# A change to a kernel

A Trainium2 kernel in raw Bass for eight cores. Each change is traced through the code before it is run; then its result is given, and at the end why.

## The inputs

From the reference program:

~~~python
kernel_name = 'mk_seq_preln_d1_jaxref_2048_46e308'
~~~

The reference program's inputs, by name, type and shape, before any split over the cores:

~~~text
L0_attn_x: float32 [4, 4096, 2048]
L0_attn_Wq: float32 [2048, 2048]
L0_attn_Wk: float32 [2048, 2048]
L0_attn_Wv: float32 [2048, 2048]
L0_attn_Wo: float32 [2048, 2048]
L0_attn_norm_w: float32 [2048]
L0_ffn_gate_w: float32 [8, 2048]
L0_ffn_w1: float32 [8, 1024, 2048]
L0_ffn_w2: float32 [8, 2048, 1024]
L0_ffn_w3: float32 [8, 1024, 2048]
L0_ffn_ws1: float32 [1024, 2048]
L0_ffn_ws2: float32 [2048, 1024]
L0_ffn_ws3: float32 [1024, 2048]
~~~

## The kernel

This version passes the check below. Parts that the changes do not touch are left out, as marked.

~~~python
from collections import deque
import numpy as np
import concourse.bass as bass
import concourse.mybir as mybir
from concourse.bass_utils import run_bass_kernel_spmd
from concourse.alu_op_type import AluOpType as OP
F32 = mybir.dt.float32
BF16 = mybir.dt.bfloat16
I32 = mybir.dt.int32
U32 = mybir.dt.uint32
AF = mybir.ActivationFunctionType
AX = mybir.AxisListType
D = 2048
# ... lines 14 to 16 left out
CAP = 640
NX = 8
SLOTS = NX * CAP
# ... lines 20 to 26 left out
BLOCKS += [(e, CAP // 128, [(0, 256), (256, CAP - 256)]) for e in range(NX)]
# ... lines 28 to 89 left out
for _e in range(NX):
# ... lines 91 to 111 left out
    return i if q == 0 else 3 + (q - 1) * 4 + i
def ln_tile(L):
    return (0, L) if L < 3 else (1 + (L - 3) // 4, (L - 3) % 4)
class Kernel:
    def __init__(self):
        nc = self.nc = bass.Bass("TRN2", target_bir_lowering=False)
        din = lambda n, s: nc.dram_tensor(n, s, F32, kind="ExternalInput").ap()
        self.x_own = din("x_own", [TOK, D])
        self.x_pre = din("x_pre", [PRE, D])
        self.wq_t = din("wq_t", [H, 128, D])
        self.wk_t = din("wk_t", [H, 128, D])
        self.wv_t = din("wv_t", [8, 128, 16 * 256])
        self.wo_t = din("wo_t", [16, 128, D])
        self.nw_t = din("nw_t", [128, 16])
        self.gw_t = din("gw_t", [128, 128])
        self.w1_t = din("w1_t", [9, 8, 128, D])
        self.w3_t = din("w3_t", [9, 8, 128, D])
        self.w2_t = din("w2_t", [9, 8, 128, D])
        self.out = nc.dram_tensor("out", [TOK, D], F32, kind="ExternalOutput").ap()
        dint = lambda n, s, dt: nc.dram_tensor(n, s, dt, kind="Internal").ap()
        self.y1d = dint("y1d", [TOK, D], F32)
        self.x2d = dint("x2d", [16, 128, D], BF16)
        self.xs = dint("xs", [SLOTS, D], BF16)
        self.eo = dint("eo", [SLOTS, D], BF16)
        self.wob = dint("wob", [16, 128, D], BF16)
        self.wcb = dint("wcb", [NCP, 128, D], BF16)
        at = lambda n, s, dt, o: nc.alloc_sbuf_tensor_at(n, s, dt, offset=SB0 + o)
        self.xT = [at("xT%d" % i, [128, 16, 512], BF16, i * 16384) for i in range(4)]
        self.wo = [at("wo%d" % i, [128, 4, D], BF16, i * 16384) for i in range(4)]
        self.ob = at("ob", [128, 16, TOK], BF16, 65536)
# ... lines 142 to 148 stand in the diff
        self.wk = [at("wk%d" % i, [128, D], BF16, 171008 + 4096 * i) for i in range(2)] + [self.wk3]
        self.wq = [at("wq%d" % i, [128, D], BF16, 179200 + 4096 * i) for i in range(2)] + [self.wq3]
        self.xn2 = [at("xn2_%d" % i, [128, D], BF16, 131072 + 4096 * i) for i in range(3)]
        self.y1 = [at("y1_%d" % i, [128, D], F32, 143360 + 8192 * i) for i in range(2)]
        self.x2T = at("x2T", [128, D], BF16, 159744)
        self.s0x = [at("s0x%d" % i, [128, 4, D], BF16, 172032 + 16384 * i) for i in range(2)]
        o = 187392
        self.th = at("th", [128, 512], BF16, o)
        self.ramp = at("ramp", [128, 128], F32, o)
        self.AB = at("AB", [128, 1040], F32, o + 1024)
        self.FW = at("FW", [128, 1040], F32, o + 5184)
        self.kd = at("kd", [128, 512], BF16, o + 9344)
        self.kT = at("kT", [128, 512], BF16, o + 10368)
        self.qt = [at("qt%d" % i, [128, 512], BF16, o + 11392 + 1024 * i) for i in range(2)]
        self.scb = at("scb", [128, 512], BF16, o + 13440)
        self.sq = at("sq", [128, 512], BF16, o + 14464)
        self.Sp = at("Sp", [128, 512], BF16, o + 15488)
        self.Tt = at("Tt", [128, 3, 128], F32, o + 16512)
        self.T = at("T", [128, 3, 128], F32, o + 18048)
        o = 206976
        self.iden = at("iden", [128, 128], BF16, o)
        self.mask = at("mask", [128, 128], BF16, o + 256)
        self.tri = at("tri", [128, 128], BF16, o + 512)
        self.ones = at("ones", [128, 128], BF16, o + 768)
        self.rst = at("rst", [128, 1040], BF16, o + 1024)
        self.nw = at("nw", [128, 16], F32, o + 3104)
        self.gw = at("gw", [128, 128], BF16, o + 3168)
        self.cst = at("cst", [128, 8], F32, o + 3424)
        self.iota8 = at("iota8", [128, 8], F32, o + 3456)
        self.G = at("G", [128, 2, 4], F32, o + 3488)
        self.ql = at("ql", [128, 2, 16], F32, o + 5088)
        self.st1 = at("st1", [128, 24], F32, o + 3584)
        self.st2 = at("st2", [128, 24], F32, o + 3712)
        self.mv2 = at("mv2", [128, 4], F32, o + 3808)
        self.lg = at("lg", [128, 8], F32, o + 3872)
        self.mx = at("mx", [128, 8], F32, o + 3904)
        self.ix = at("ix", [128, 8], U32, o + 3936)
        self.ex = at("ex", [128, 8], F32, o + 3968)
        self.rt = at("rt", [128, 16], F32, o + 4000)
        self.m12 = at("m12", [128, 2, 8], F32, o + 4064)
        self.mr = at("mr", [128, 2, 8], F32, o + 4128)
        self.sel = at("sel", [128, 8], BF16, o + 4192)
        self.cnt = at("cnt", [128, 8], F32, o + 4224)
        self.r8 = at("r8", [128, 8], F32, o + 4256)
        self.idx = at("idx", [128, 16, 2], I32, o + 4288)
        self.wts = at("wts", [128, 16, 2], F32, o + 4416)
        self.cov = at("cov", [128, 16, 8], F32, o + 4544)
        self.flag = at("flag", [128, 8], I32, o + 5056)
        self.Gs = at("Gs", [128, 2, 4], F32, o + 5216)
# ... lines 198 to 203 stand in the diff
        self.xst = [at("xst%d" % i, [128, D], BF16, 40960 + 4096 * i) for i in range(5)]
        self.gb = at("gb", [128, 8, CAP], BF16, 114688)
        self.eos = [at("eos%d" % i, [128, D], BF16, p) for i, p in enumerate((124928, 131072))]
        self.sil = [at("sil%d" % i, [128, 512], BF16, o + 1024 + 1024 * i) for i in range(2)]
        self.s3x = [at("s3x%d" % i, [128, 4, D], BF16, p) for i, p in enumerate((0, 40960))]
        self.g3 = [at("g3_%d" % i, [128, 8, 512], BF16, p) for i, p in enumerate((20480, 28672))]
        gg = [at("gg%d" % i, [128, D], BF16, p)
              for i, p in enumerate((16384, 36864, 57344, 114688, 118784, 61440))]
        self.gg = [gg[0:2], gg[2:4], gg[4:6]]
        self.acc = [self.y1[0], self.y1[1]]
        self.acc += [at("acc%d" % (2 + i), [128, D], F32, p)
                     for i, p in enumerate((172032, 180224, 188416, 196608, 0, 8192, 40960, 49152))]
        ring = [163840, 167936] + [65536 + 4096 * i for i in range(12)] + [135168, 139264, 159744]
        self.wr = [at("wr%d" % i, [128, D], BF16, p) for i, p in enumerate(ring)]
        self.fx = at("fx", [128, 4, D], BF16, 0)
        self.f13 = [at("f13_%d" % i, [128, D], BF16, 16384 + 4096 * i) for i in range(2)]
        self.f2 = [at("f2_%d" % i, [128, D], BF16, 24576 + 4096 * i) for i in range(8)]
        self.fg = at("fg", [128, 8, 512], BF16, 57344)
        self.fs = at("fs", [128, 512], BF16, 65536)
        self.fo = at("fo", [128, D], F32, 66560)
        self.ps = nc.alloc_psum_tensor("ps", [128, 8, 512], F32)
        self.CONSTS = [0.25, -0.5, EPS_LN, EPS_RMS]
        for i, val in enumerate(self.CONSTS):
            nc.const_aps.register(F32, float(val), self.cst[:, i:i + 1])
        sem = nc.alloc_semaphore
        self.d_cst = sem("d_cst")
        self.d_xp = [sem("d_xp%d" % i) for i in range(NSTG)]
        self.d_wk = [sem("d_wk%d" % i) for i in range(3)]
        self.d_wq = [sem("d_wq%d" % i) for i in range(3)]
        self.d_wv = [[sem("d_wv%d_%d" % (i, j)) for j in range(2)] for i in range(2)]
        self.d_cp = sem("d_cp")
        self.d_wo = [sem("d_wo%d" % i) for i in range(4)]
# ... lines 236 to 242 stand in the diff
        self.d_eo = [sem("d_eo%d" % i) for i in range(2)]
        self.d_acc = [sem("d_acc%d" % i) for i in range(NACC)]
        self.d_out = [sem("d_out%d" % i) for i in range(NACC)]
        self.d_gg = [sem("d_gg%d" % i) for i in range(3)]
        self.d_wr = [sem("d_wr%d" % i) for i in range(NRING)]
        self.p_iota = sem("p_iota")
        self.v_cst = sem("v_cst")
        self.v_tmp = sem("v_tmp")
        self.v_ag1 = sem("v_ag1")
        self.a_rs1 = sem("a_rs1")
        self.v_xn1 = sem("v_xn1")
        self.t_ln = sem("t_ln")
        self.a_ln = sem("a_ln")
        self.t_k = sem("t_k")
        self.t_q = sem("t_q")
        self.t_v = sem("t_v")
        self.t_kT = sem("t_kT")
        self.t_sc = sem("t_sc")
        self.t_u = sem("t_u")
        self.t_o = sem("t_o")
        self.t_ss = sem("t_ss")
        self.a_th1 = sem("a_th1")
        self.a_w = sem("a_w")
        self.a_kT = sem("a_kT")
        self.a_sp = sem("a_sp")
        self.a_thq = sem("a_thq")
        self.a_v = sem("a_v")
        self.a_sq = sem("a_sq")
        self.v_mask = sem("v_mask")
        self.v_f2 = sem("v_f2")
# ... lines 273 to 354 left out
    def pe_k(self, t, g):
# ... lines 356 to 363 left out
        ins.then_inc(self.t_k, 1)
# ... lines 365 to 489 left out
    def pe_program(self, t):
        t.wait_ge(self.v_cst, 1)
# ... lines 492 to 527 left out
            if before:
                self.pe_ss(t, g - 1)
            for L in tiles[1:2]:
                self.pe_ln(t, L)
            if after:
                for u in v_second(g):
                    self.pe_v(t, u)
        self.pe_wo(t, 0, 2, 0, 12)
        self.banks.extendleft([(6, (self.a_sq, 64)), (5, (self.v_T, t_count(NG - 1, 2))),
                               (4, (self.a_kT, NG)), (3, (self.v_mask, 64))])
        for n in range(16):
            for dg in range(4):
                self.pe_wo(t, n, dg, 12 if n == 0 and dg < 3 else 0)
                if (n, dg) == (0, 3):
                    self.pe_o(t, NG - 1)
                if (n, dg) == (1, 0):
                    self.pe_ss(t, NG - 1)
                if n == 0 and dg == 0:
                    t.wait_ge(self.d_cst, 32)
                if dg == 0 and n >= 2:
                    self.pe_gate(t, n - 2, self.take)
                if dg == 3 and n >= 2:
                    self.pe_rank(t, n - 2, self.take)
                if dg == 3 and n >= 1:
                    self.pe_x2(t, n - 1, self.take)
        self.pe_ffn(t)
        t.wait_ge(self.v_flag, 1)
        r = t.value_load(self.flag[0:1, 0:1])
        with t.If(r > CAP):
            self.pe_general(t)
# ... lines 558 to 564 stand in the diff
                    ins = t.transpose(self.pbf(b)[:, k * 128:(k + 1) * 128],
                                      self.xst[j][:, (8 * hf + k) * 128:(8 * hf + k + 1) * 128],
                                      self.iden[:, :])
            ins.then_inc(self.t_xg, 1)
    def pe_ffn(self, t):
        self.banks.appendleft((7, (self.a_rc, 2)))
        for b in range(NB):
            self.pe_hidden(t, b, BLOCKS[b][2])
            if b == 0:
                t.wait_ge(self.v_flag, 1)
                count = [t.value_load(self.rows[0:1, e:e + 1]) for e in range(NX)]
                one = t.to_reg(1)
                self.cols = [t.shape_register(e) for e in range(NX)]
                for e in range(NX):
                    width = t.value_load(self.wide[0:1, e:e + 1], min_val=NARROW, max_val=CAP - 256)
                    t.move_shape([self.cols[e]], [[(one, width), (one, one), (one, one), (one, one)]])
            if b < NX:
                self.pe_xg(t, b)
            self.pe_down(t, b)
            if 0 < b < NB - 1:
                banks = deque(self.banks)
                with t.If(count[b - 1] > 512):
                    self.pe_fifth(t, b, True)
                self.banks = banks
                with t.Else():
                    self.pe_fifth(t, b, False)
    def pe_hidden(self, t, b, splits):
        if 0 < b < NB - 1:
            t.wait_ge(self.a_xg, 5 * b)
            t.wait_ge(self.v_xg, 5 * b)
        for ic in range(8):
# ... lines 596 to 632 left out
        for ic in range(8):
# ... lines 634 to 648 left out
        for ic in range(8):
# ... lines 650 to 667 left out
    def pe_general(self, t):
# ... lines 669 to 671 left out
        for e in range(NX):
# ... lines 673 to 730 left out
        r = (4 * q - 1 if q else 0) + 2 * p
        if j >= 2 and q == 0:
            a.wait_ge(self.t_u, SLOT[0, 2 * j - 3] + 1)
        elif j >= 2:
            a.wait_ge(self.t_o, own(SLOT[q, 2 * j - 3]))
        a.wait_ge(self.t_v, n + 1)
        a.copy(self.v[j % 2][:, r:r + m, :],
               self.ps[:, self.bank["v", n], 0:256 * m].rearrange("p (i e) -> p i e", e=256)
               ).then_inc(self.a_v, 1)
    def act_gates(self, a, g):
        a.wait_ge(self.a_th1, g + 1)
        if g:
            a.wait_ge(self.v_scan, g)
        src = self.tiles(self.th, NT[g])
        a.activation(self.halves(self.AB, 1, 520, NT[g]), src, AF.Tanh, scale=0.25, bias=0.25)
        a.activation(self.halves(self.AB, 261, 520, NT[g]), src, AF.Exp, scale=-0.5,
                     bias=-0.5).then_inc(self.a_w, 1)
    def act_th1(self, a, g):
        w = 128 * NT[g]
        a.wait_ge(self.t_k, g + 1)
        if g and own(g - 1):
            a.wait_ge(self.v_qq, own(g - 1))
        if g:
            a.wait_ge(self.a_w, g)
        a.activation(self.th[:, 0:w], self.ps[:, self.bank["k", g], 0:w], AF.Tanh,
                     scale=0.5).then_inc(self.a_th1, 1)
    def act_ob(self, a, g):
        q, h = QH[g]
        a.wait_ge(self.t_o, own(g))
        if own(g) > 1:
# ... lines 761 to 768 stand in the diff
            a.wait_ge(self.t_q, own(SLOT[4, 2]))
        if (q, h) == (1, 14):
            a.wait_ge(self.t_v, VN[6, 4, 1] + 1)
        a.mul(self.ob[:, h, (q - 1) * 512:q * 512], self.ps[:, 6, :], self.nw[:, h:h + 1])
        a.activation(self.sq[:, :], self.ps[:, 6, :], AF.Square).then_inc(self.a_sq, 1)
    def act_x2(self, a, n):
        if n >= 8:
            a.wait_ge(self.d_x2, 16 * n)
            a.wait_ge(self.t_gate, n)
        for hf in range(2):
            a.wait_ge(self.t_x2, 2 * n + hf + 1)
            a.copy(self.x2_of(n)[:, 1024 * hf:1024 * (hf + 1)],
                   self.pbf(self.bank["x2", n, hf])).then_inc(self.a_x2, 1)
    def act_ex(self, a, n):
        a.wait_ge(self.v_mx, n + 1)
        if n:
            a.wait_ge(self.v_idx, n)
        a.activation(self.ex[:, :], self.mx[:, :], AF.Exp, bias=self.rt[:, 0:1],
                     accum_out=self.rt[:, 1:2]).then_inc(self.a_ex, 1)
    def act_kt(self, a, g):
        w = 128 * NS[g]
        a.wait_ge(self.t_kT, g + 1)
        if g:
            a.wait_ge(self.t_u, g)
        a.copy(self.kT[:, 0:w], self.pbf(4)[:, 0:w]).then_inc(self.a_kT, 1)
    def act_sp(self, a, g):
        h = QH[g][1]
        a.wait_ge(self.v_Gs, own(g))
        a.wait_ge(self.v_T, t_count(PH[g], NS[PH[g]] - 1))
# ... lines 798 to 809 left out
    def act_program(self, a):
        self.na_tmp = 0
        a.wait_ge(self.v_cst, 1)
# ... lines 813 to 819 left out
        a.wait_ge(self.v_cst, 2)
# ... lines 821 to 882 left out
        with a.If(r > CAP):
            a.wait_ge(self.f_go, 1)
            for n in range(8 * 4 * NX):
# ... lines 886 to 889 left out
    def act_ffn(self, a):
        for b, (e, nt, splits) in enumerate(BLOCKS):
# ... lines 892 to 903 left out
            if b < NX:
# ... lines 905 to 929 left out
    def dve_norm(self, v, L):
        v.wait_ge(self.a_rs1, L + 1)
        src = self.xp[L % NSTG]
        v.tensor_scalar(src[:, :], src[:, :], self.mvp[:, L, 0:1], self.mvp[:, L, 3:4],
                        OP.subtract, OP.mult).then_inc(self.v_xn1, 1)
    def dve_gates(self, v, g):
# ... lines 936 to 938 left out
        v.tensor_scalar(f, f, 0.5, 0.5, OP.mult, OP.add)
        v.tensor_single_scalar(w, w, 1.0, OP.add).then_inc(self.v_f2, 1)
    def dve_chain(self, v, g):
# ... lines 942 to 946 left out
        v.tensor_tensor_scan(self.FW[:, 0:w], self.AB[:, 0:w], self.rst[:, 0:w], 0.0,
                             OP.mult, OP.add).then_inc(self.v_scan, 1)
# ... lines 949 to 955 left out
    def dve_G(self, v, g):
# ... lines 957 to 965 left out
        if q:
            v.scalar_tensor_tensor(Gt[:, 0:1], self.ql[:, q % 2, h:h + 1], BACK, first[:, 0:1],
                                   OP.mult, OP.mult)
        ins = v.scalar_tensor_tensor(Gt[:, 1:nt], end[:, 0:nt - 1], BACK, first[:, 1:nt], OP.mult, OP.mult)
# ... lines 970 to 972 left out
        if q:
            v.wait_ge(self.v_G, g + 1)
            v.tensor_scalar(self.Gs[:, g % 2, 0:nt], Gt[:, 0:nt], BACK, None, OP.mult).then_inc(self.v_Gs, 1)
    def dve_mask(self, v, g):
# ... lines 977 to 981 left out
        v.tensor_tensor(self.scb[:, :].rearrange("p (i t) -> p i t", t=128),
                        self.ps[:, 3, :].rearrange("p (i t) -> p i t", t=128), mk,
                        OP.mult).then_inc(self.v_mask, 1)
    def dve_state(self, v, g):
# ... lines 986 to 993 left out
        for i in range(n):
# ... lines 995 to 1001 left out
            if q or i:
                v.scalar_tensor_tensor(dst, src, self.G[:, g % 2, i:i + 1],
                                       self.ps[:, 5, i * 128:(i + 1) * 128],
                                       OP.mult, OP.add).then_inc(self.v_T, 1)
            else:
                v.tensor_copy(dst, self.ps[:, 5, 0:128]).then_inc(self.v_T, 1)
    def dve_q(self, v, g):
        b = self.bank["q", g]
        v.wait_ge(self.a_thq, own(g))
        v.scalar_tensor_tensor(self.ps[:, b, :], self.th[:, :], 1.0, self.ps[:, b, :],
                               OP.add, OP.mult).then_inc(self.v_qq, 1)
# ... lines 1013 to 1016 left out
        v.tensor_tensor(self.tiles(self.qt[own(g) % 2], 4), self.ps[:, b, :].rearrange(
            "p (i s t) -> p i s t", s=2, t=64), self.halves(self.FW, 260, 261, 4),
            OP.mult).then_inc(self.v_qt, 1)
    def dve_norm2(self, v, n):
# ... lines 1021 to 1024 left out
        v.tensor_scalar(self.xn2[n % 3][:, :], self.y1[n % 2][:, :], self.mv2[:, 0:1], self.mv2[:, 3:4],
                        OP.subtract, OP.mult).then_inc(self.v_xn2, 1)
# ... lines 1027 to 1031 left out
    def dve_pick(self, v, n):
# ... lines 1033 to 1041 left out
        v.tensor_scalar(self.rt[:, 0:1], self.mx[:, 0:1], -1.0, None, OP.mult).then_inc(self.v_mx, 1)
# ... lines 1043 to 1052 left out
    def dve_rank(self, v, n):
# ... lines 1054 to 1057 left out
        v.tensor_tensor(self.r8[:, :], self.ps[:, b, 0:8], self.cnt[:, :], OP.add).then_inc(self.v_tmp, 1)
        self.nv_tmp += 1
        v.wait_ge(self.v_tmp, self.nv_tmp)
        v.tensor_tensor(self.cnt[:, :], self.ps[:, b, 8:16], self.cnt[:, :], OP.add).then_inc(self.v_cnt, 1)
    def dve_place(self, v, n):
        rt = self.rt
        v.wait_ge(self.v_cnt, n + 1)
        v.tensor_tensor(self.mr[:, 0, :], self.m12[:, 0, :], self.r8[:, :], OP.mult)
        v.tensor_tensor(self.mr[:, 1, :], self.m12[:, 1, :], self.r8[:, :], OP.mult).then_inc(self.v_tmp, 1)
        self.nv_tmp += 1
        v.wait_ge(self.v_tmp, self.nv_tmp)
        v.wait_ge(self.a_ex, n + 1)
        v.reciprocal(rt[:, 8:9], rt[:, 1:2])
        v.reduce_sum(rt[:, 4:6], self.mr[:, :, :], axis=AX.X).then_inc(self.v_tmp, 1)
        self.nv_tmp += 1
        v.wait_ge(self.v_tmp, self.nv_tmp)
        v.tensor_scalar(rt[:, 6:8], rt[:, 4:6], float(CAP), None, OP.is_ge)
        v.tensor_scalar(rt[:, 10:12], self.ex[:, 0:2], rt[:, 8:9], None, OP.mult)
        v.scalar_tensor_tensor(rt[:, 12:14], rt[:, 2:4], float(CAP), rt[:, 4:6], OP.mult,
                               OP.add).then_inc(self.v_tmp, 1)
        self.nv_tmp += 1
        v.wait_ge(self.v_tmp, self.nv_tmp)
        v.tensor_tensor(rt[:, 14:16], rt[:, 10:12], rt[:, 6:8], OP.mult)
        v.scalar_tensor_tensor(self.idx[:, n, :], rt[:, 6:8], FAR, rt[:, 12:14], OP.mult,
                               OP.add).then_inc(self.v_idx, 1)
        v.wait_ge(self.v_idx, n + 1)
        v.tensor_tensor(self.wts[:, n, :], rt[:, 10:12], rt[:, 14:16], OP.subtract)
        v.tensor_scalar(self.mr[:, 0, :], self.m12[:, 0, :], rt[:, 14:15], None,
                        OP.mult).then_inc(self.v_tmp, 1)
        self.nv_tmp += 1
        v.wait_ge(self.v_tmp, self.nv_tmp)
        ins = v.scalar_tensor_tensor(self.cov[:, n, :], self.m12[:, 1, :], rt[:, 15:16], self.mr[:, 0, :],
                                     OP.mult, OP.add)
        if n == 15:
            ins.then_inc(self.v_tmp, 1)
            self.nv_tmp += 1
            v.wait_ge(self.v_tmp, self.nv_tmp)
            v.tensor_copy(self.rows[:, :], self.cnt[:, :])
            v.tensor_scalar(self.r8[:, :], self.cnt[:, :], 256.0, float(NARROW), OP.subtract,
                            OP.max).then_inc(self.v_tmp, 1)
            self.nv_tmp += 1
# ... lines 1099 to 1104 stand in the diff
        elif step in (3, 6):
            self.dve_place(v, 13 + step // 3)
    def dve_wo(self, v):
        v.wait_ge(self.a_rc, 1)
        for n in range(16):
            y = self.y1[n % 2]
            if n == 12:
                v.wait_ge(self.a_rc, 2)
            v.wait_ge(self.d_xr[n % 2], 16 * (n // 2 + 1))
            for dg in range(4):
                m = 4 * n + dg + 1
                sl = slice(dg * 512, (dg + 1) * 512)
                v.wait_ge(self.t_wo, m)
                v.scalar_tensor_tensor(y[:, sl], self.ps[:, self.bank["wo", n, dg], :],
                                       self.rcol[:, n:n + 1], y[:, sl], OP.mult,
                                       OP.add).then_inc(self.v_y1, 1)
                if dg == 0 and n >= 1:
                    self.dve_norm2(v, n - 1)
                v.wait_ge(self.v_y1, m)
                v.bn_stats(self.st2[:, 6 * dg:6 * dg + 6], y[:, sl]).then_inc(self.v_st2, 1)
                if dg == 1 and n >= 2:
                    self.dve_lg(v, n - 2)
                    self.dve_pick(v, n - 2)
            v.wait_ge(self.v_st2, 4 * (n + 1))
            if n:
                v.wait_ge(self.v_xn2, n)
            v.bn_aggr(self.mv2[:, 0:2], self.st2[:, :]).then_inc(self.v_ag2, 1)
            if n >= 2:
                self.dve_rank(v, n - 2)
                self.dve_place(v, n - 2)
        self.dve_norm2(v, 15)
    def dve_consts(self, v):
        for i, val in enumerate(self.CONSTS):
            v.memset(self.cst[:, i:i + 1], float(val))
        v.memset(self.mask[:, :], 0.0).then_inc(self.v_tmp, 1)
# ... lines 1140 to 1146 stand in the diff
        v.tensor_scalar(self.mask[64:128, 64:128], self.xrow[64:128, 64:128], 0.0, BACK,
                        OP.is_le, OP.mult).then_inc(self.v_cst, 1)
    def dve_clear(self, v):
        v.memset(self.ones[:, :], 1.0)
        v.memset(self.rst[:, :], 0.0)
        v.memset(self.AB[:, :], 0.0).then_inc(self.v_tmp, 1)
        self.nv_tmp += 1
        v.wait_ge(self.v_tmp, self.nv_tmp)
        v.memset(self.part(self.rst, 0, [[65, 16]]), SMALL)
        v.memset(self.cnt[:, :], 0.0).then_inc(self.v_cst, 1)
    def dve_program(self, v):
        self.nv_tmp = 0
        self.dve_consts(v)
        self.dve_clear(v)
        self.dve_stats(v, 0)
        self.dve_stats(v, 1)
        self.dve_norm(v, 0)
        self.dve_stats(v, 2)
        self.dve_norm(v, 1)
        self.dve_norm(v, 2)
        v.wait_ge(self.v_cst, 2)
        self.dve_gates(v, 0)
        self.dve_chain(v, 0)
        self.dve_G(v, 0)
        self.dve_stats(v, 3)
        self.dve_stats(v, 4)
        self.dve_norm(v, 3)
        self.dve_stats(v, 5)
        self.dve_norm(v, 4)
        self.dve_stats(v, 6)
        self.dve_norm(v, 5)
        self.dve_norm(v, 6)
        for g in range(NG):
            q = QH[g][0]
            after = g + 1 < NG and QH[g + 1][0] > 0
            if g + 1 < NG:
                self.dve_gates(v, g + 1)
            for L in LN_AT.get(g, ()):
                self.dve_stats(v, L)
            if q:
                self.dve_mask(v, g)
            self.dve_state(v, g)
            if g + 1 < NG:
                self.dve_chain(v, g + 1)
                if after:
                    self.dve_q(v, g + 1)
# ... lines 1193 to 1200 stand in the diff
        r = v.value_load(self.flag[0:1, 0:1])
        with v.If(r > CAP):
            self.dve_general(v)
    def dve_mix(self, v, T):
        b, u = ABUF[8 + T], AUSE[8 + T]
        y = self.acc[b]
        g1, g2 = self.gg[T % 3]
        v.wait_ge(self.d_acc[b], 16 * (u + 1))
        v.wait_ge(self.d_gg[T % 3], 32 * (T // 3 + 1))
        v.scalar_tensor_tensor(y[:, :], g1[:, :], self.wts[:, T, 0:1], y[:, :], OP.mult,
                               OP.add).then_inc(self.v_tmp, 1)
        self.nv_tmp += 1
# ... lines 1213 to 1218 stand in the diff
                for s, (off, w) in enumerate(splits):
                    n = HN[b, ic, s]
                    v.wait_ge(self.a_sil, n)
                    v.wait_ge(self.t_u3, n)
                    dst = (self.gb[:, ic, off:off + w] if 0 < b < NB - 1
                           else (self.g3 if b else self.g0)[s][:, ic, :])
                    v.tensor_tensor(dst, self.sil[n % 2][:, 0:w], self.ps[:, self.bank[1, b, ic, s], 0:w],
                                    OP.mult).then_inc(self.v_g, 1)
                if b == 0 and ic < 3:
                    if ic:
                        self.dve_rank(v, 13 + ic)
                    if ic < 2:
# ... lines 1231 to 1239 stand in the diff
                    v.wait_ge(self.t_xg, n + 1)
                    v.tensor_copy(self.xg[b % 2][:, 8:16, j * 128:(j + 1) * 128],
                                  self.pbf(self.bank["xg", n, 1]).rearrange("p (k t) -> p k t", t=128)
                                  ).then_inc(self.v_xg, 1)
            if b == 0:
                for tt in range(nt):
                    y = self.acc[ABUF[tt]]
                    v.wait_ge(self.d_acc[ABUF[tt]], 16 * (AUSE[tt] + 1))
                    for dg in range(4):
                        sl = slice(dg * 512, (dg + 1) * 512)
                        v.wait_ge(self.t_y, YN[b, tt, dg])
                        v.tensor_tensor(y[:, sl], self.ps[:, self.bank["y", b, tt, dg], :], y[:, sl],
                                        OP.add).then_inc(self.v_z, 1)
            elif b < NB - 1:
                for tt in range(nt):
                    m = (b - 1) * 5 + tt
                    if m >= 2:
                        v.wait_ge(self.d_eo[m % 2], 16 * (m // 2))
                    for dg in (1, 3):
                        v.wait_ge(self.t_y, YN[b, tt, dg])
                        v.tensor_copy(self.eos[m % 2][:, dg * 512:(dg + 1) * 512],
                                      self.ps[:, self.bank["y", b, tt, dg], :]).then_inc(self.v_eo, 1)
            else:
                for tt in range(nt):
                    T = 8 + tt
                    y = self.acc[ABUF[T + 8]]
                    if T < 14:
                        self.dve_mix(v, T + 2)
                    v.wait_ge(self.v_mix, T + 1)
                    for dg in range(4):
# ... lines 1270 to 1273 left out
    def dve_general(self, v):
        v.wait_ge(self.f_go, 1)
        n = 0
        for e in range(NX):
            for blk in range(4):
                u = 4 * e + blk
                for ic in range(8):
# ... lines 1281 to 1283 left out
                    v.tensor_tensor(self.fg[:, ic, :], self.fs[:, :], self.ps[:, 1, :],
                                    OP.mult).then_inc(self.f_gd, 1)
                for tt in range(4):
                    v.wait_ge(self.f_y, n + 1)
                    v.wait_ge(self.f_ld, 16 * (n + 1))
                    for dg in range(4):
                        sl = slice(dg * 512, (dg + 1) * 512)
                        ins = v.scalar_tensor_tensor(self.fo[:, sl], self.ps[:, 4 + dg, :],
                                                     self.cov[:, 4 * blk + tt, e:e + 1], self.fo[:, sl],
                                                     OP.mult, OP.add)
                    ins.then_inc(self.f_add, 1)
                    n += 1
    def pool_wk(self, p, h):
        if h >= 3:
            p.wait_ge(self.t_k, SLOT[4, WPREV[h]] + 1)
        p.dma_start(self.wk[WBUF[h]][:, :], self.wk_t[h, :, :]).then_inc(self.d_wk[WBUF[h]], 16)
    def pool_wq(self, p, h):
        if h >= 3:
            p.wait_ge(self.t_q, own(SLOT[4, WPREV[h]]))
        p.dma_start(self.wq[WBUF[h]][:, :], self.wq_t[h, :, :]).then_inc(self.d_wq[WBUF[h]], 16)
    def pool_wv(self, p, j):
        w = WVBUF[j]
        c = WVUSE[w].index(j)
        if c:
            p.wait_ge(self.t_v, VN[WVUSE[w][c - 1], 4, 1] + 1)
        for hf in range(2):
            p.dma_start(self.wv[w][:, 2048 * hf:2048 * (hf + 1)],
                        self.wv_t[j, :, 2048 * hf:2048 * (hf + 1)]).then_inc(self.d_wv[w][hf], 16)
    def pool_x(self, p, L):
        if L >= NSTG:
            p.wait_ge(self.t_ln, 2 * (L - NSTG) + 2)
        src = self.x_pre[L * 128:(L + 1) * 128, :] if L < 3 else self.x_own[(L - 3) * 128:(L - 2) * 128, :]
        p.dma_start(self.xp[L % NSTG][:, :], src).then_inc(self.d_xp[L % NSTG], 16)
    def pool_copy(self, p, c):
        if c[0] == "wo":
            p.dma_start(self.wob[c[1], :, :], self.wo_t[c[1], :, :]).then_inc(self.d_cp, 16)
        else:
            p.dma_start(self.wcb[CPY[c], :, :], self.w_block(c[0], c[1])).then_inc(self.d_cp, 16)
    def w_block(self, e, j):
        return self.w2_t[e, j - 16, :, :] if j >= 16 else (self.w3_t if j % 2 else self.w1_t)[e, j // 2, :, :]
# ... lines 1324 to 1331 stand in the diff
                                 self.xn2[n % 3][:, :], None, bounds_check=self.limit,
                                 oob_is_err=False).then_inc(self.d_sc[n % 3], 16)
    def pool_gather(self, p, T):
        if T < 3:
            for i in range(2):
                p.wait_ge(self.d_eo[i], 16 * 20)
            p.wait_ge(self.d_x2, 16 * 16)
            p.wait_ge(self.t_gate, 16)
        else:
            p.wait_ge(self.v_mix, T - 2)
        for c in range(2):
            p.indirect_dma_start(self.gg[T % 3][c][:, :], None, self.eo[:, :],
                                 bass.IndirectOffsetOnAxis(self.idx[:, T, c:c + 1].bitcast(U32), 0),
                                 bounds_check=self.limit, oob_is_err=False).then_inc(self.d_gg[T % 3], 16)
    def pool_chunk(self, p, c):
        b, j = c // 24, c % 24
        e = BLOCKS[b][0]
        if c == 0:
            p.wait_ge(self.t_o, 64)
            p.wait_ge(self.d_cp, 16 * len(COPIES))
        elif c == 2:
            p.wait_ge(self.t_wo, 64)
        elif c == 14:
            for i in range(3):
                p.wait_ge(self.d_sc[i], 32 * len(range(i, 16, 3)))
            p.wait_ge(self.t_x2, 32)
        elif c == 16:
            p.wait_ge(self.d_x2, 16 * 16)
            p.wait_ge(self.t_gate, 16)
        elif c >= NRING:
            o, i = (c - NRING) // 24, (c - NRING) % 24
            if i < 16:
                p.wait_ge(self.t_u3, HN[o, i // 2, len(BLOCKS[o][2]) - 1])
            else:
                p.wait_ge(self.t_y, YN[o, BLOCKS[o][1] - 1, 3])
        src = self.wcb[CPY[e, j], :, :] if (e, j) in CPY else self.w_block(e, j)
        p.dma_start(self.wr[c % NRING][:, :], src).then_inc(self.d_wr[c % NRING], 16)
    def pool_program(self, p):
        self.limit = p.to_reg(SLOTS - 1)
# ... lines 1371 to 1376 stand in the diff
        self.pool_wk(p, 0)
        self.pool_wv(p, 0)
        for L in range(3, 7):
            self.pool_x(p, L)
        self.pool_wq(p, 0)
        self.pool_wk(p, 1)
        self.pool_wq(p, 1)
        p.dma_start(self.nw[:, :], self.nw_t[:, :]).then_inc(self.d_cst, 16)
        p.dma_start(self.gw[:, :], self.gw_t[:, :]).then_inc(self.d_cst, 16)
        self.pool_x(p, 7)
        self.pool_x(p, 8)
        self.pool_wv(p, 1)
        self.pool_wk(p, 2)
        self.pool_wq(p, 2)
        for L in range(9, NX1):
            self.pool_x(p, L)
        for g, (q, h) in enumerate(QH):
            for nh in range(3, H):
                if SLOT[4, WPREV[nh]] == g:
                    self.pool_wk(p, nh)
                    self.pool_wq(p, nh)
            for j in range(2, 8):
                w = WVUSE[WVBUF[j]]
                if VSLOT[w[w.index(j) - 1], 4, 1] == g:
                    self.pool_wv(p, j)
            for c in COPY_AT[g]:
                p.wait_ge(self.t_k, g + 1)
                self.pool_copy(p, c)
        self.pool_chunk(p, 0)
        self.pool_chunk(p, 1)
# ... lines 1407 to 1423 left out
        with p.If(r > CAP):
            p.wait_ge(self.f_go, 1)
            n = 0
            for e in range(NX):
# ... lines 1428 to 1449 left out
    def sp_wo(self, s, i):
        s.wait_ge(self.t_k, SLOT[i + 1, 15] + 1)
# ... lines 1452 to 1473 left out
            s.wait_ge(self.t_u3, HN[NB - 1, 7, 1])
        if 8 <= a < 16:
            s.wait_ge(self.d_out[ABUF[a - 8]], 16 * (AUSE[a - 8] + 1))
        s.dma_start(self.acc[b][:, :], self.y1d[T * 128:(T + 1) * 128, :]).then_inc(self.d_acc[b], 16)
    def sp_out(self, s, a):
        T = a if a < 8 else a - 8
        b = ABUF[a]
        if a < 8:
            s.wait_ge(self.v_z, 4 * (a + 1))
            dst = self.y1d
        else:
            if T < 8:
                s.wait_ge(self.v_mix, T + 1)
            else:
                s.wait_ge(self.v_cmb, 4 * (T - 7))
            dst = self.out
        s.dma_start(dst[T * 128:(T + 1) * 128, :], self.acc[b][:, :]).then_inc(self.d_out[b], 16)
    def sp_last(self, s):
        for dg in range(4):
            sl = slice(dg * 512, (dg + 1) * 512)
            s.wait_ge(self.v_cmb, 29 + dg)
            s.dma_start(self.out[15 * 128:16 * 128, sl], self.acc[ABUF[23]][:, sl]).then_inc(
                self.d_out[ABUF[23]], 16)
    def sp_xst(self, s, e, j):
        if e == 0 and j == 0:
            for i in range(3):
                s.wait_ge(self.d_sc[i], 32 * len(range(i, 16, 3)))
            s.wait_ge(self.t_wo, 64)
        if e:
            s.wait_ge(self.t_xg, 5 * (e - 1) + j + 1)
# ... lines 1504 to 1513 stand in the diff
        self.sp_wo(s, 1)
        self.sp_x(s, 1)
        self.sp_wo(s, 2)
        self.sp_wo(s, 3)
        for n in range(16):
            self.sp_y1(s, n)
            if n + 2 < 16:
                self.sp_x(s, n + 2)
            if n:
                self.sp_x2(s, n - 1)
        self.sp_x2(s, 15)
        self.sp_acc(s, 0)
        self.sp_acc(s, 1)
        for j in range(5):
            self.sp_xst(s, 0, j)
        for a in range(2, 5):
            self.sp_acc(s, a)
        for a in range(8):
            self.sp_out(s, a)
            if a + 5 < 8:
                self.sp_acc(s, a + 5)
            if a < 5:
                self.sp_xst(s, 1, a)
        for e in range(NX):
            if 1 <= e < NX - 1:
                for j in range(5):
                    self.sp_xst(s, e + 1, j)
            for tt in range(5):
                m = 5 * e + tt
                s.wait_ge(self.a_eo, 2 * (m + 1))
# ... lines 1544 to 1570 left out
        with s.If(r > CAP):
# ... lines 1572 to 1574 left out
            for e in range(NX):
# ... lines 1576 to 1648 left out
~~~

## The check

Each version is built for the chip and then run in the instruction-level simulator with its race detector on. The run must end, and the outputs must be finite and agree with the reference within bounds. A version can fail by a data race, a semaphore race, a deadlock, NaN or inf, wrong values, a read of memory that it has not written, or a refusal by the build. The simulator fills memory that was never written with NaN and refuses most reads of bytes that still belong to an earlier tile. The race detector takes semaphore waits and drains, with what follows from them, as order. Queue order serves between TensorE's matmuls and transposes, except in the row-tile case below; on another engine it does not order a compute instruction's write after an earlier compute instruction's read, whatever the distance. It also counts as data races, when nothing orders them, two engines on one PSUM bank and 32-partition quadrant, reads included; two matmuls from different row tiles of one tiling mode into one bank and quadrant; and two Pool instructions in which different Q7 cores both read or both write the same 16 partitions, the cores being counted from each operand's start partition. A wait on an engine's compute instruction covers its earlier compute instructions. Most reads of SBUF or PSUM bytes last written under another tensor's name are refused, padding included.

## Change 1, to the kernel above

~~~diff
--- before.py
+++ after.py
@@ -142,7 +142,6 @@
         self.xp = [at("xp%d" % i, [128, D], BF16, 65536 + 4096 * (4 + i)) for i in range(NSTG)]
         self.wk3 = at("wk2", [128, D], BF16, 65536 + 4096 * 11)
         self.wq3 = at("wq2", [128, D], BF16, 65536 + 4096 * 12)
-        self.zt = at("zt", [128, D], BF16, 65536 + 4096 * 13)
         self.xpT = at("xpT", [128, 16, PRE], BF16, 131072)
         self.v = [at("v%d" % i, [128, 19, 256], BF16, p) for i, p in enumerate((143360, 161280))]
         self.wv = [at("wv%d" % i, [128, 4096], BF16, p) for i, p in enumerate((153088, 122880))]
@@ -198,6 +197,8 @@
         self.rows = at("rows", [128, 8], I32, o + 5376)
         self.wide = at("wide", [128, 8], I32, o + 5408)
         self.mvp = at("mvp", [128, NX1, 4], F32, o + 5440)
+        self.pj = at("pj", [128, 5], F32, o + 5744)
+        self.keep = at("keep", [128, 5 * NX], I32, 204928)
         self.rcol = at("rcol", [128, 32], F32, o + 5248)
         self.g0 = [at("g0_%d" % i, [128, 8, 512], BF16, p) for i, p in enumerate((114688, 122880))]
         self.xg = [at("xg%d" % i, [128, 16, CAP], BF16, 20480 * i) for i in range(2)]
@@ -236,7 +237,8 @@
         self.d_xr = [sem("d_xr%d" % i) for i in range(2)]
         self.d_y1 = [sem("d_y1_%d" % i) for i in range(2)]
         self.d_x2 = sem("d_x2")
-        self.d_zero = sem("d_zero")
+        self.v_keep = sem("v_keep")
+        self.v_kept = sem("v_kept")
         self.d_sc = [sem("d_sc%d" % i) for i in range(3)]
         self.d_s3x = [sem("d_s3x%d" % i) for i in range(2)]
         self.d_xst = [sem("d_xst%d" % i) for i in range(5)]
@@ -558,7 +560,7 @@
     def pe_xg(self, t, e):
         for j in range(5):
             n = 5 * e + j
-            t.wait_ge(self.d_xst[j], 16 * (e + 1))
+            t.wait_ge(self.v_kept, n + 1)
             for hf in range(2):
                 b = self.take(t, ("xg", n, hf), (self.v_xg if hf else self.a_xg, n + 1))
                 for k in range(8):
@@ -761,8 +763,6 @@
             a.wait_ge(self.t_ss, own(g) - 1)
         if (q, h) == (1, 4):
             a.wait_ge(self.t_ln, 2 * NX1)
-        if (q, h) == (1, 13):
-            a.wait_ge(self.d_zero, 16 * (SLOTS // 128))
         if (q, h) == (1, 11):
             a.wait_ge(self.t_k, SLOT[4, 2] + 1)
         if (q, h) == (1, 12):
@@ -1099,6 +1099,10 @@
             v.wait_ge(self.v_tmp, self.nv_tmp)
             v.tensor_scalar(self.wide[:, :], self.r8[:, :], float(CAP - 256), None, OP.min)
             v.reduce_max(self.flag[:, 0:1], self.cnt[:, :], axis=AX.X).then_inc(self.v_flag, 1)
+            for e in range(NX):
+                ins = v.tensor_scalar(self.keep[:, 5 * e:5 * e + 5], self.pj[:, :], self.cnt[:, e:e + 1], -1.0,
+                                      OP.is_lt, OP.mult)
+            ins.then_inc(self.v_keep, 1)
     def dve_left(self, v, step):
         if step in (1, 4):
             self.dve_pick(v, 14 + step // 4)
@@ -1140,7 +1144,7 @@
         self.nv_tmp += 1
         v.wait_ge(self.v_tmp, self.nv_tmp)
         v.memset(self.mask[0:64, 64:128], BACK)
-        v.wait_ge(self.p_iota, 2)
+        v.wait_ge(self.p_iota, 3)
         v.tensor_single_scalar(self.iden[:, :], self.xrow[:, :], 0.0, OP.is_equal)
         v.tensor_single_scalar(self.tri[:, :], self.xrow[:, :], 0.0, OP.is_lt)
         v.tensor_scalar(self.mask[0:64, 0:64], self.xrow[0:64, 0:64], 0.0, BACK, OP.is_ge, OP.mult)
@@ -1193,8 +1197,6 @@
                 self.dve_G(v, g + 1)
             for L in LN_AT.get(g, ()):
                 self.dve_norm(v, L)
-            if g == 11:
-                v.memset(self.zt[:, :], 0.0).then_inc(self.v_cst, 1)
         self.dve_wo(v)
         self.dve_ffn(v)
         v.wait_ge(self.v_flag, 1)
@@ -1213,6 +1215,13 @@
         v.wait_ge(self.v_tmp, self.nv_tmp)
         v.scalar_tensor_tensor(y[:, :], g2[:, :], self.wts[:, T, 1:2], y[:, :], OP.mult,
                                OP.add).then_inc(self.v_mix, 1)
+    def dve_keep(self, v, e, j):
+        if e == 0 and j == 0:
+            v.wait_ge(self.v_keep, 1)
+        v.wait_ge(self.d_xst[j], 16 * (e + 1))
+        rows = self.xst[j][:, :].bitcast(I32)
+        v.tensor_scalar(rows, rows, self.keep[:, 5 * e + j:5 * e + j + 1], None,
+                        OP.bitwise_and).then_inc(self.v_kept, 1)
     def dve_ffn(self, v):
         for b, (e, nt, splits) in enumerate(BLOCKS):
             for ic in range(8):
@@ -1231,9 +1240,14 @@
                         self.dve_lg(v, 14 + ic)
                     for step in LATE[ic]:
                         self.dve_left(v, step)
+                if 0 < b < NX and ic >= 3:
+                    self.dve_keep(v, b, ic - 3)
                 if b == NB - 1:
                     for T in MIXES[ic]:
                         self.dve_mix(v, T)
+            if b == 0:
+                for j in range(5):
+                    self.dve_keep(v, 0, j)
             if b < NX:
                 for j in range(5):
                     n = 5 * b + j
@@ -1324,8 +1338,6 @@
     def pool_scatter(self, p, n):
         p.wait_ge(self.v_idx, n + 1)
         p.wait_ge(self.v_xn2, n + 1)
-        if n == 0:
-            p.wait_ge(self.d_zero, 16 * (SLOTS // 128))
         for c in range(2):
             p.indirect_dma_start(self.xs[:, :],
                                  bass.IndirectOffsetOnAxis(self.idx[:, n, c:c + 1].bitcast(U32), 0),
@@ -1371,6 +1383,8 @@
         p.iota(self.xrow[:, :], [[-1, 128]], channel_multiplier=1,
                allow_small_or_imprecise_dtypes=True).then_inc(self.p_iota, 1)
         p.iota(self.iota8[:, :], [[1, 8]], channel_multiplier=0,
+               allow_small_or_imprecise_dtypes=True).then_inc(self.p_iota, 1)
+        p.iota(self.pj[:, :], [[128, 5]], channel_multiplier=1,
                allow_small_or_imprecise_dtypes=True).then_inc(self.p_iota, 1)
         for L in range(3):
             self.pool_x(p, L)
@@ -1504,10 +1518,6 @@
         r = e * CAP + j * 128
         s.dma_start(self.xst[j][:, :], self.xs[r:r + 128, :]).then_inc(self.d_xst[j], 16)
     def sp_program(self, s):
-        s.wait_ge(self.v_cst, 3)
-        for i in range(SLOTS // 128):
-            s.wait_ge(self.t_k, 15 + i)
-            s.dma_start(self.xs[i * 128:(i + 1) * 128, :], self.zt[:, :]).then_inc(self.d_zero, 16)
         s.wait_ge(self.d_cp, 16 * len(COPIES))
         self.sp_wo(s, 0)
         self.sp_x(s, 0)
~~~

### Trace

1. The diff in order.
   - `zt` is dropped. `pj` [128,5] F32 comes in at o+5744 and `keep` [128,40] I32 at 204928.
   - `d_zero` gives way to `v_keep` and `v_kept`.
   - `pe_xg` waits on `v_kept` at n+1 in place of `d_xst[j]`.
   - `act_ob` loses its `d_zero` wait.
   - `dve_place` at n = 15 writes `keep` in eight instructions. The `p_iota` target becomes 3.
   - The `zt` memset, third increment of `v_cst`, goes.
   - `dve_keep` masks `xst[j]` in place. It is called at ic 3..7 of blocks 1..7 and after the hidden part of block 0.
   - `pool_scatter` loses its `d_zero` wait, a third iota writes `pj`, and SP's 40 zero stores to `xs` go.

2. Does any wait still need the removed increments? The printed waits on `v_cst` ask for 1 or 2, apart from the deleted `s.wait_ge(self.v_cst, 3)`. The two increments left come from `dve_consts` and `dve_clear`. The act wait at (1,13) protected `zt`, which lay on `ob[:, 13]`; without `zt` there is nothing to protect. The scatter wait ordered zero stores before scatters, and those stores are gone. Closed for the printed lines.

3. Where does `keep` lie? Its bytes are 204928..205088. `Tt` starts at 187392+16512 = 203904 and ends at 205440, so `keep` is inside it. The highest late buffer below, acc at 196608, ends at 204800; `s0x1` ends at 188416+16384 = 204800. `T` starts at 205440. Nothing printed overwrites `keep` after block 0. `Tt` belongs to the attention groups. By n = 15 DVE has waited on `t_wo` up to 64 and on many of its own semaphores, so the old accesses are behind it.

4. Where does `pj` lie? `mvp` begins at o+5440 and holds NX1*16 bytes. With 3 prefix and 16 own tiles NX1 is 19, so 304 bytes, ending at o+5744 exactly. `pj` ends at o+5764 = 212740 before SB0. Against the 208 KiB of 212992 that leaves 252 bytes for SB0, whose line is left out; growth is 20 bytes, or 32 if rounded. The named bytes do not overlap. But o+5744 is not a multiple of 32, while the neighbouring offsets are: `sel` takes 16 bytes and its successor stands 32 on. If a write to `mvp` also claimed padding up to o+5760, `pj` columns 0..3 would belong to `mvp`, since `dve_stats` writes `mvp` after the iota. The printed lines do not show that explicitly placed tensors are padded. This remains a possible G.

5. Is the mask right? `pj[p,j]` = 128j + p. `keep` = (pj < cnt[e]) * -1.0, which is -1 or -0.0, stored as int32 0xFFFFFFFF or 0. Take cnt = 300: j = 2 keeps p < 44 (rows 256..299), j = 3 and 4 keep none. Ranks start at 0, so written slots are e*CAP + 0..cnt-1. With cnt above 640 all five tiles keep all rows, all of which were scattered. `cnt` is added from columns 8:16 of the rank product, and `dve_place` waits `v_cnt` at 16, so it is final. `flag[0:1]` being used as the largest count shows the count is held per partition; `rank` adds it row by row, which needs it equal on each.

6. Is the masking instruction legal? `rows` is bf16 [128,2048] seen as int32 [128,1024], SBUF, 4096-byte aligned. The Trainium skill, on DVE scalar operands and raw-bit mode, says AND is exact on the 32-bit lane and that a 4-byte pointer scalar reaches it as raw bits, NaN payloads intact. So NaN AND 0 = 0 and kept pairs are unchanged. The in-place output equals the input address for address, so a two-port mode reads each element before its own write. One tensor input and a pointer scalar both start in quadrant 0.

7. Who writes `xs` rows at and above cnt now? Nobody. `sp_xst` loads all 128 rows, e.g. rows 384..511 of expert 0, so DMA brings NaN fill from DRAM into `xst`. The simulator supplies NaN for such bytes; the stated refusal concerns bytes of another name, and `xs` has a single name. The NaN reaches only the integer AND, not a matmul: `pe_xg` waits `v_kept`. So the transpose sees zeros. A stricter check on moved NaN is not shown.

8. Ordering of `keep`. Eight writes, the last increments `v_keep`; `dve_keep(0,0)` waits 1, which covers the earlier ones. `pj` is written by Pool and DVE waited `p_iota` 3 in `dve_consts`, so all three iotas are complete. `v_keep` and `v_kept` have one incrementing engine each.

9. Ordering of `xst`. The DMA of (e,j) waits `t_xg` 5(e-1)+j+1. `dve_keep(e,j)` waits `d_xst[j]` at 16(e+1). PE waits `v_kept` 5e+j+1. First: e=0,j=0 waits 16 then gives 1. Middle: e=3,j=2 waits 64 and gives 18, PE wants n+1 = 18. Last: e=7,j=4 waits 128 and gives 40, PE wants 40. The call order b then j matches n. DMA of the next expert follows the transposes, which follow the mask.

10. Can DVE block for ever in `dve_keep`? Block 0: `xst(0,j)` needs all scatters, hence `v_idx` 16, reached in `dve_left` at ic = 2, before the calls. Block 1: `sp_xst(1,a)` follows `sp_out(a)`, which needs `v_z` 4(a+1), given in the down part of block 0, before hidden 1. Block 2: `xst(2,j)` follows SP's eo stores for e=0, which need `a_eo` 10 from block 1; those and DVE's copies precede hidden 2. Block 7 needs expert 5's stores, from block 6. PE's `pe_xg(b)` comes after hidden(b), and DVE's five calls lie inside hidden(b), with loads not depending on hidden(b). No cycle.

11. Weighing. Masks, counts and orders agree. Two doubts remain: `pj` directly behind `mvp` at an offset not a multiple of 32, and DMA reads of unwritten `xs` rows. The riskiest new access is that load of unwritten rows; `t.wait_ge(self.v_kept, n + 1)` behind the AND closes it. The forecast is a pass, with G the likeliest failure.

Verdict before the run: it passes the check (chance of passing: 68 in 100).

### Result

The version was refused by the build.

~~~text
AssertionError: SBUF tensor pj_123 offset=229232 not aligned to 32
  line 1649, in kernel: nc = Kernel().build()
  line 200, in __init__: self.pj = at("pj", [128, 5], F32, o + 5744)
  line 138, in <lambda>: at = lambda n, s, dt, o: nc.alloc_sbuf_tensor_at(n, s, dt, offset=SB0 + o)
~~~

## Trying a fix

Step 4 named the offset. The message's 229232 is SB0 plus 206976 + 5744, so SB0 is 16512, a multiple of 32, while 5744 leaves remainder 16. The next legal offset, o + 5760, clears `mvp` even rounded to 320 bytes; `keep` at 204928 is aligned. With `pj` moved alone, the build ran out of semaphores at `self.f_st = sem("f_st")`: the change frees `d_zero` but allocates `v_keep` and `v_kept`, one more than before. `v_kept` carries order from DVE to PE and must stay. `v_keep` is raised and awaited by DVE only, so `v_tmp` with `nv_tmp`, which already orders DVE's own steps, can serve. The wait then stands directly behind the eight writes of `keep`, in `dve_place` at n = 15, before every `dve_keep`.

~~~diff
--- before.py
+++ after.py
@@ -198,5 +198,5 @@
         self.wide = at("wide", [128, 8], I32, o + 5408)
         self.mvp = at("mvp", [128, NX1, 4], F32, o + 5440)
-        self.pj = at("pj", [128, 5], F32, o + 5744)
+        self.pj = at("pj", [128, 5], F32, o + 5760)
         self.keep = at("keep", [128, 5 * NX], I32, 204928)
         self.rcol = at("rcol", [128, 32], F32, o + 5248)
@@ -238,5 +238,4 @@
         self.d_y1 = [sem("d_y1_%d" % i) for i in range(2)]
         self.d_x2 = sem("d_x2")
-        self.v_keep = sem("v_keep")
         self.v_kept = sem("v_kept")
         self.d_sc = [sem("d_sc%d" % i) for i in range(3)]
@@ -1103,5 +1102,7 @@
                 ins = v.tensor_scalar(self.keep[:, 5 * e:5 * e + 5], self.pj[:, :], self.cnt[:, e:e + 1], -1.0,
                                       OP.is_lt, OP.mult)
-            ins.then_inc(self.v_keep, 1)
+            ins.then_inc(self.v_tmp, 1)
+            self.nv_tmp += 1
+            v.wait_ge(self.v_tmp, self.nv_tmp)
     def dve_left(self, v, step):
         if step in (1, 4):
@@ -1217,6 +1218,4 @@
                                OP.add).then_inc(self.v_mix, 1)
     def dve_keep(self, v, e, j):
-        if e == 0 and j == 0:
-            v.wait_ge(self.v_keep, 1)
         v.wait_ge(self.d_xst[j], 16 * (e + 1))
         rows = self.xst[j][:, :].bitcast(I32)
~~~

`pj` starts at 229248 and ends at 229280 when rounded to 32 bytes, below the partition's 229376. The semaphore total is again that of the passing kernel. Every later wait on `v_tmp` follows `nv_tmp`, so the added count shifts them together. Two risks stay untested because the build stopped first: the loads of `xs` rows that nothing has written, and the int32 view with its int32 pointer scalar. The first weighs most. Chance of passing: 62 in 100.

The patched version produced NaN or inf.

~~~text
NonfiniteError: xs has 202752 nan elements, 77.34375%
~~~

### A second try, on top of the first

The first try's two faults, offset and semaphore total, are gone; the run now shows one they hid. The message counts 202752 NaN elements of `xs`. Divided by D = 2048 that is 99 rows, and 77.34375 per cent of 128 rows is 99. So one load in `sp_xst` fetched a tile with 29 scattered rows and 99 that nothing wrote. The deleted `self.zt` stores had filled them, and the AND in `dve_keep` comes only after the load. A repair must not read those rows while nothing has written them. Viewing the load as integers would still read rows that nothing wrote. A Pool gather, whose index passes `limit` where `pj` is at or above `cnt`, skips them. `xst` gets its own finite bytes before the first gather, and the AND still clears stale rows.

~~~diff
--- before.py
+++ after.py
@@ -200,4 +200,6 @@
         self.pj = at("pj", [128, 5], F32, o + 5760)
         self.keep = at("keep", [128, 5 * NX], I32, 204928)
+        self.gidx = at("gidx", [128, 5 * NX], I32, 205088)
+        self.past = at("past", [128, 5 * NX], F32, 205248)
         self.rcol = at("rcol", [128, 32], F32, o + 5248)
         self.g0 = [at("g0_%d" % i, [128, 8, 512], BF16, p) for i, p in enumerate((114688, 122880))]
@@ -1098,6 +1100,9 @@
             v.wait_ge(self.v_tmp, self.nv_tmp)
             v.tensor_scalar(self.wide[:, :], self.r8[:, :], float(CAP - 256), None, OP.min)
-            v.reduce_max(self.flag[:, 0:1], self.cnt[:, :], axis=AX.X).then_inc(self.v_flag, 1)
+            for j in range(5):
+                v.memset(self.xst[j][:, :], 0.0)
             for e in range(NX):
+                v.tensor_scalar(self.past[:, 5 * e:5 * e + 5], self.pj[:, :], self.cnt[:, e:e + 1], FAR,
+                                OP.is_ge, OP.mult)
                 ins = v.tensor_scalar(self.keep[:, 5 * e:5 * e + 5], self.pj[:, :], self.cnt[:, e:e + 1], -1.0,
                                       OP.is_lt, OP.mult)
@@ -1105,4 +1110,8 @@
             self.nv_tmp += 1
             v.wait_ge(self.v_tmp, self.nv_tmp)
+            for e in range(NX):
+                v.scalar_tensor_tensor(self.gidx[:, 5 * e:5 * e + 5], self.pj[:, :], float(e * CAP),
+                                       self.past[:, 5 * e:5 * e + 5], OP.add, OP.add)
+            v.reduce_max(self.flag[:, 0:1], self.cnt[:, :], axis=AX.X).then_inc(self.v_flag, 1)
     def dve_left(self, v, step):
         if step in (1, 4):
@@ -1355,7 +1364,19 @@
                                  bass.IndirectOffsetOnAxis(self.idx[:, T, c:c + 1].bitcast(U32), 0),
                                  bounds_check=self.limit, oob_is_err=False).then_inc(self.d_gg[T % 3], 16)
+    def pool_xst(self, p, e):
+        if e == 0:
+            p.wait_ge(self.v_flag, 1)
+        for j in range(5):
+            if e:
+                p.wait_ge(self.t_xg, 5 * (e - 1) + j + 1)
+            m = 5 * e + j
+            p.indirect_dma_start(self.xst[j][:, :], None, self.xs[:, :],
+                                 bass.IndirectOffsetOnAxis(self.gidx[:, m:m + 1].bitcast(U32), 0),
+                                 bounds_check=self.limit, oob_is_err=False).then_inc(self.d_xst[j], 16)
     def pool_chunk(self, p, c):
         b, j = c // 24, c % 24
         e = BLOCKS[b][0]
+        if 0 < b < NX and j == 9:
+            self.pool_xst(p, b)
         if c == 0:
             p.wait_ge(self.t_o, 64)
@@ -1367,4 +1388,5 @@
                 p.wait_ge(self.d_sc[i], 32 * len(range(i, 16, 3)))
             p.wait_ge(self.t_x2, 32)
+            self.pool_xst(p, 0)
         elif c == 16:
             p.wait_ge(self.d_x2, 16 * 16)
@@ -1515,6 +1537,4 @@
         if e:
             s.wait_ge(self.t_xg, 5 * (e - 1) + j + 1)
-        r = e * CAP + j * 128
-        s.dma_start(self.xst[j][:, :], self.xs[r:r + 128, :]).then_inc(self.d_xst[j], 16)
     def sp_program(self, s):
         s.wait_ge(self.d_cp, 16 * len(COPIES))
~~~

Only scattered rows are gathered; the others keep finite `xst` bytes and the AND clears them. `v_flag` now follows the memsets and `gidx`. The gathers stand at chunk 14 and at chunk 24e + 9, before the waits on block e - 1's down part, so no cycle shows. SP keeps its waits. The new tiles end at 205408, below `T`. The main risk is that a gather is judged on all of `xs[:, :]`, NaN rows included; left-out Pool lines are another. Chance of passing: 50 in 100.

The patched version passed the check.

The run confirms that the patched version, not run on a chip, builds and passes. It cures the refusal and the NaN load: rows not below the count are no longer read, and the AND clears stale bytes. Given up are SP's direct `xst` loads; 40 gathers now stand in Pool's queue among its chunk loads. Where chunk 14 and the scatters stand rests on left-out Pool lines, and that `FAR` carries an index past `limit` rests on its left-out value. The offset and the semaphore total, called the first try's faults above, were faults of change 1 that the first try mended. Apart from `pj` moved alone, no hunk was tested alone.

## Why change 1 failed

Three rules count; the first gave the printed refusal, and the other two faults lay behind it. A tensor that this kernel's `at(...)` places at a fixed SBUF offset must start on a multiple of 32; that is the allocator's own assertion. The Trainium skill's SBUF page asks for element-size alignment of an operand, which `pj` meets here with its 4-byte dtype, so the allocator is stricter than that rule. Before the change, the printed late offsets, such as 5376, 5408 and 5440, all kept to it.

Semaphores are finite: the Trainium skill's overview gives 256 per NeuronCore, of which some are reserved. The change frees one name and allocates two, so its total grew by one.

The check also fails a DMA load of rows that nothing has written, as the `NonfiniteError` on `xs` shows, and an integer AND afterwards does not excuse the DMA that makes the read. Before the change, SP's 40 zero stores wrote all 5120 rows of `xs`, and `pool_scatter` waited for them, so each later row load found written bytes. The mask idea stands once the load itself skips the unwritten rows.

On a chip. The build refuses this version, so no program exists and nothing reaches a chip.

The trace in hindsight. Step 4 had the deciding fact of the refusal and misread it. It wrote that "o+5744 is not a multiple of 32, while the neighbouring offsets are", then asked only whether `mvp` might claim padding. It assumed that `at(...)`, which calls `nc.alloc_sbuf_tensor_at`, accepts any offset. The evenly spaced offsets were the clue: `sel` holds 16 bytes of `[128, 8]` BF16 at o+4192, yet `cnt` starts at o+4224.

The same step's space sum used the wrong frame. It set 212740 "before SB0" against 212992 and left 252 bytes for `SB0`. `SB0` is 16512, so `pj` would have ended at 229252, below 224 KiB = 229376. Space was not the fault, but the sum did not show that.

Step 6 called `xst` 4096-byte aligned, also without the base: `SB0` leaves 128 modulo 4096. The int32 view needs 4-byte alignment, which it has, so its conclusion is not touched.

Step 1 listed that `d_zero` gives way to `v_keep` and `v_kept`, and no step counted the semaphores.

Step 7 saw that rows at and above `cnt` reach `xst` as NaN and read the check too narrowly: the check lists a read of memory that the version has not written as a failure in its own right. Step 11 rightly called that load the riskiest access, but held that the wait on `v_kept` closes it. The wait orders PE behind the AND; it does nothing for the load that comes before. The first try's run failed on just this. The patched version keeps the order of steps 9 and 10 between mask and transposes, but moves the loads to Pool, so its pass does not test those steps for loads on SP.

To carry over. When a change adds a tensor through `alloc_sbuf_tensor_at`, called as this kernel's `at(...)` calls it, reduce each new offset modulo 32, base included, and treat a remainder as a build refusal even where the operand's element alignment is met. Count the semaphores freed and added as well. When a change removes a fill, look at the first read of the bytes it filled: a mask placed after that read does not make it legal.
